# A change to a kernel

A Trainium2 kernel in raw Bass. Each change is traced through the code before it is run; then its result is given, and at the end why.

## The inputs

From the reference program:

~~~python
kernel_name = 'mk_macaron_d1_jaxref_r8_b83ca2'
~~~

The reference program's inputs, by name, type and shape:

~~~text
L0_attn_x: float32 [2, 1024, 256]
L0_attn_wq: float32 [256, 16, 128]
L0_attn_wk: float32 [256, 16, 128]
L0_attn_wv: float32 [256, 16, 128]
L0_attn_wo: float32 [16, 128, 256]
L0_ffn_gate_w: float32 [8, 256]
L0_ffn_w_up: float32 [704, 256]
L0_ffn_w_gate: float32 [704, 256]
L0_ffn_w_down: float32 [256, 704]
L0_ffn_up_A: float32 [8, 16, 256]
L0_ffn_up_B: float32 [8, 704, 16]
L0_ffn_gate_A: float32 [8, 16, 256]
L0_ffn_gate_B: float32 [8, 704, 16]
L0_ffn_down_A: float32 [8, 16, 704]
L0_ffn_down_B: float32 [8, 256, 16]
~~~

## The kernel

This version passes the check below. Parts that the changes do not touch are left out, as marked.

~~~python
from contextlib import ExitStack
import numpy as np
import concourse.bass as bass
from concourse import mybir
ALU = mybir.AluOpType
ACT = mybir.ActivationFunctionType
AX = mybir.AxisListType
F32 = mybir.dt.float32
F32R = mybir.dt.float32r
BF16 = mybir.dt.bfloat16
U32 = mybir.dt.uint32
I32 = mybir.dt.int32
ds = bass.ds
P = 128
BATCH, SEQ, D = 2, 1024, 256
TOKENS = BATCH * SEQ
TILES = TOKENS // P
SEQ_TILES = SEQ // P
KT = D // P
CHUNK = 512
CHUNKS = TOKENS // CHUNK
CT = CHUNK // P
HEADS, HD = 16, 128
PAIRS = HEADS // 2
EXPERTS, RANK, HIDDEN = 8, 16, 704
ER = EXPERTS * RANK
FULL = HIDDEN // P
TAIL = HIDDEN - FULL * P
# ... lines 29 to 34 left out
BASE_TILES = 2 * FULL + 1
LORA_TILES = 2 * FULL + 2
OFF_A = 0
OFF_ROUTE = OFF_A + KT * 2 * ER
OFF_BASE = OFF_ROUTE + KT * EXPERTS
OFF_LORA = OFF_BASE + KT * BASE_TILES * P
OFF_DOWN_A = OFF_LORA + LORA_TILES * P
# ... lines 42 to 58 stand in the diff
STEPS = UNITS * SEQ_TILES
# ... lines 60 to 65 stand in the diff
RAW_OF = {"k": 0, "q": 1, "v": 2, "o": 2}
def tile_groups(i):
    first = 1 - i % 2
# ... lines 69 to 74 left out
def build(nc, x_in, ffn_w, expand_w, attn_w, rope_w, out):
    with ExitStack() as ctx:
        def sem(name):
            return ctx.enter_context(nc.semaphore(name))
        def sbuf(stack, name, shape, dt=F32):
            return stack.enter_context(nc.sbuf_tensor(name, shape, dt))
        x_sb = sbuf(ctx, "x_sb", [P, TILES, D])
        xnT_h = sbuf(ctx, "xnT_h", [P, KT, TOKENS], F32R)
        xnT_l = sbuf(ctx, "xnT_l", [P, KT, TOKENS], F32R)
        ident = sbuf(ctx, "ident", [P, P])
        causal = sbuf(ctx, "causal", [P, SEQ], BF16)
        stats = sbuf(ctx, "stats", [P, 2, CT, 6])
        mean_var = sbuf(ctx, "mean_var", [P, 2, CT, 2])
# ... lines 88 to 107 stand in the diff
            base_gate = sbuf(st, "base_gate", [P, 2, CHUNK])
            up_act = sbuf(st, "up_act", [P, 2, CHUNK])
            hid = sbuf(st, "hid", [P, 2, CHUNK])
            hid_h = sbuf(st, "hid_h", [P, 2, 2, CHUNK], F32R)
# ... lines 112 to 117 left out
            top8 = sbuf(st, "top8", [P, TILES, 8])
            top_at = sbuf(st, "top_at", [P, TILES, 8], U32)
            top_f = sbuf(st, "top_f", [P, TILES, 2])
            expert_i = sbuf(st, "expert_i", [P, EXPERTS], I32)
            expert_f = sbuf(st, "expert_f", [P, EXPERTS])
            part = sbuf(st, "part", [P, 3, 2 * BATCH])
            whole = sbuf(st, "whole", [P, 2, 2 * BATCH])
            route = sbuf(st, "route", [P, TILES, 2])
# ... lines 126 to 137 stand in the diff
            v_l = sbuf(st, "v_l", [P, BATCH, SEQ_TILES, 256], F32R)
# ... lines 139 to 147 stand in the diff
            row_sum = sbuf(st, "row_sum", [P, 4])
            inv_sum = sbuf(st, "inv_sum", [P, 4])
        x_loaded = [sem(f"x_loaded{c}") for c in range(CHUNKS)]
        consts_made = sem("consts_made")
        w_loaded = [sem(f"w_loaded{i}") for i in range(PIECES)]
        expand_loaded = sem("expand_loaded")
# ... lines 154 to 160 stand in the diff
        ln_rstd = sem("ln_rstd")
        xn_ready = sem("xn_ready")
        xn_turned = sem("xn_turned")
        xn_high = sem("xn_high")
        xnT_ready = sem("xnT_ready")
        logitsT_done = sem("logitsT_done")
        logitsT_kept = sem("logitsT_kept")
        logits_ready = sem("logits_ready")
        route_chain = sem("route_chain")
# ... lines 170 to 182 left out
        base_done = sem("base_done")
# ... lines 184 to 206 left out
        wa_ready = {k: sem(f"w{k}_ready") for k in KINDS}
# ... lines 208 to 214 left out
        proj_ready = sem("proj_ready")
        v_done = sem("v_done")
        v_high = sem("v_high")
        v_ready = sem("v_ready")
        scores_done = sem("scores_done")
        max_done = sem("max_done")
        exp_done = sem("exp_done")
# ... lines 222 to 225 left out
        pT_ready = sem("pT_ready")
# ... lines 227 to 230 left out
        y_added = sem("y_added")
        stored = sem("stored")
        def need(eng, semaphore, count):
            if not isinstance(count, int) or count > 0:
                eng.wait_ge(semaphore, count)
        def low(eng, dst, src, high):
            return eng.tensor_tensor(dst, src, high.bitcast(F32), ALU.subtract)
        def logitsT(c):
            return (base_up, base_gate)[c // 2][0:EXPERTS, c % 2, :]
        def rope_low_part(eng, index, u, k):
            eng.wait_ge(proj_high, index + 1)
# ... lines 242 to 247 stand in the diff
            return ds(CHUNK * c, CHUNK)
        def w_a(w, kt, gate):
            at = OFF_A + kt * 2 * ER + gate * ER
            return w[:, at:at + ER]
        def w_route(w, kt):
            at = OFF_ROUTE + kt * EXPERTS
            return w[:, at:at + P]
        def w_base(w, kt, tile):
            at = OFF_BASE + (kt * BASE_TILES + tile) * P
            return w[:, at:at + P]
        def w_lora(w, tile):
            at = OFF_LORA + tile * P
            return w[:, at:at + P]
        def w_down_a(w, m):
            at = OFF_DOWN_A + m * ER
            return w[:, at:at + ER]
        def w_down(w, m):
            at = OFF_DOWN + m * D
# ... lines 266 to 322 left out
        def _(sp):
            def load_ffn():
                for n in range(PIECES):
                    at = slice(n * PIECE, (n + 1) * PIECE)
# ... lines 327 to 337 left out
            for c in range(CHUNKS):
                sp.dma_start(chunk_tiles(c), x_view[c]).then_inc(x_loaded[c], 16)
            load_ffn()
            sp.wait_ge(base_done, BASE_TILES * CHUNKS)
            load(0, "k")
            load(0, "q")
            sp.dma_start(rope[:], rope_w).then_inc(rope_loaded, 16)
            sp.wait_ge(lora_done, 2 * LORA_TILES * CHUNKS - 2 * CHUNKS)
            load(0, "v")
            sp.wait_ge(wa_ready["v"], 1)
# ... lines 348 to 354 stand in the diff
                sp.dma_start(out_view[c], chunk_tiles(c)).then_inc(stored, 16)
            sp.wait_ge(stored, 16 * CHUNKS)
        @block.gpsimd
        def _(pool):
            pool.memset(ident[:], 0.0).then_inc(consts_made, 1)
            pool.memset(causal[:], 0.0).then_inc(consts_made, 1)
            pool.memset(minus_half[:], -0.5).then_inc(consts_made, 1)
# ... lines 362 to 367 left out
            def layer_norm(n, k=0):
                pool.wait_ge(ln_var, n + 1)
                pool.tensor_tensor(rstd[:, k], var_eps[:, k], minus_half[:], ALU.pow).then_inc(ln_rstd, 1)
            def split_ffn(f, n):
                pool.wait_ge(w_high, SPLITS * f + n + 1)
# ... lines 373 to 382 stand in the diff
                for s in range(2):
                    pool.wait_ge(um_high, 4 * g + 3 + s)
                    if s == 0:
                        need(pool, lora_done, 22 * g)
                    low(pool, um_l[:, 2 + s], (up_act, hid)[s][:, 1], um_h[:, 2 + s])\
                        .then_inc(um_ready2, 1)
                for m in range(HT):
                    rows = P if m < FULL else TAIL
                    for j in range(2 if m < FULL else 1):
# ... lines 392 to 394 left out
                        if m == 0 and j == 0 and f == 0 and not first:
                            layer_norm(c + 3)
                    if m < FULL:
# ... lines 398 to 411 stand in the diff
            def rope_sin(index, ch):
                pool.wait_ge(proj_swapped, index + 1)
                need(pool, proj_rot, index)
                pool.tensor_tensor(rot_sin[:], swapped[:], rope[:, 1, 512 * ch:512 * ch + 512], ALU.mult)\
                    .then_inc(proj_sin, 1)
            def attention(p, first, last):
                for t in range(STEPS + (DRAIN_STEPS if last else 0)):
                    q, s = tile_at(p, t - 1)
                    if s < STEPS and not (first and t == 0):
                        n = P * (s % SEQ_TILES + 1)
                        pool.wait_ge(inv_done, STEPS * q + s + 1)
# ... lines 423 to 425 left out
                    side = side_work(p, t, first, last)
                    if side and side[0] == "proj":
                        rope_sin(side[2], side[3] // 2)
# ... lines 429 to 434 stand in the diff
                rope_sin(k, k // 2)
                if k == 0:
                    layer_norm(2 * CHUNKS - 1)
# ... lines 438 to 447 left out
        def _(act):
            def split_ffn(f, n):
                act.wait_ge(w_loaded[n // 2], 16 * (f + 1))
                at = slice(n * SPLIT, (n + 1) * SPLIT)
                act.activation(w_h[:, at], w_in[:, at], ACT.Copy).then_inc(w_high, 1)
# ... lines 453 to 462 stand in the diff
                act.activation(maskT_h[:], ps[:, BU, :], ACT.Copy).then_inc(mask_high, 1)
                for e in range(EX_C2 + 1):
                    act.wait_ge(spread_done, 6 * g + e + 1)
                    act.activation(spread[:, e], ps[:, SPREAD_BANKS[e], :], ACT.Copy).then_inc(spread_kept, 1)
                    for s in ((), (), (), (0,), (1,), (2, 3))[e]:
                        act.wait_ge(um_raw, 4 * g + s + 1)
                        act.activation(um_h[:, s], (up_act, hid)[s % 2][:, s // 2], ACT.Copy).then_inc(um_high, 1)
                for m in range(HT):
                    rows = P if m < FULL else TAIL
                    act.wait_ge(base_done, 11 * g + (2 * m + 1 if m > 0 else 2))
# ... lines 473 to 476 left out
                    act.activation(base_up[0:rows, m % 2], ps[0:rows, BU, :], ACT.Copy).then_inc(base_up_kept, 1)
                    for j in range(2):
                        act.wait_ge(up_summed, 12 * g + 2 * m + j + 1)
                        act.activation(up_act[0:rows, j], up_act[0:rows, j], ACT.Silu).then_inc(up_act_done, 1)
# ... lines 481 to 483 left out
                        act.activation(hid_h[0:rows, m % 2, j], hid[0:rows, j], ACT.Copy).then_inc(hid_high, 1)
                    act.wait_ge(mixed_done, 6 * g + m + 1)
                    act.activation(mixed_h[0:rows, m % 2], mixed[0:rows], ACT.Copy).then_inc(mixed_high, 1)
# ... lines 487 to 505 stand in the diff
            def split_pair(kind, p):
                act.wait_ge(wa_loaded[kind], 16 * (p + 1))
# ... lines 508 to 529 left out
            def attention(p, first, last):
                for t in range(STEPS + (DRAIN_STEPS if last else 0)):
                    tile = tile_of_step(p, t, T_LAG + 1, first)
                    if tile:
# ... lines 534 to 536 left out
                        for n, (slot, count) in enumerate(tile_groups(i)):
                            act.wait_ge(turned, groups_before(q, s) + n + 1)
                            bank = T_BANK + (GROUPS_AT[i] + n) % 2
# ... lines 540 to 546 left out
                    if chunk:
                        u, c, index, _, _ = chunk
                        dst = oA_h[:, 256 * c:256 * c + 256] if u % 2 == 0 else oB_h[:, c % 2]
# ... lines 550 to 554 left out
                    if t < STEPS:
                        view, a, n = score_view(t % 2, t % SEQ_TILES)
                        act.wait_ge(max_done, STEPS * p + t + 1)
                        if not (first and t < 4):
                            act.wait_ge(turned, groups_through(*tile_at(p, t - 4)))
                        act.activation(probs[t % 4][:, 0:a * n].rearrange("p (a n) -> p a n", a=a), view, ACT.Exp,
                                       bias=neg_max[:, t % 4:t % 4 + 1], scale=-1.0,
                                       accum_out=row_sum[:, t % 4:t % 4 + 1]).then_inc(exp_done, 1)
# ... lines 563 to 566 left out
                    if t == 17 and not last:
                        split_pair("v", p + 1)
                    if t == 21 and not last:
# ... lines 570 to 576 stand in the diff
            swap_halves(0, 0)
            for k in range(4):
# ... lines 579 to 588 left out
            attention(PAIRS - 1, False, True)
            ffn(1)
        @block.vector
# ... lines 592 to 599 stand in the diff
                    ins = dve.bn_aggr(mean_var[:, k, tt, :], stats[:, k, tt, :])
# ... lines 601 to 620 stand in the diff
                    dve.wait_ge(route_chain, steps[0])
                def of_batch(b):
                    return slice(b * SEQ_TILES, (b + 1) * SEQ_TILES)
                def logits(tile):
# ... lines 625 to 637 stand in the diff
                for b in range(BATCH):
                    ins = dve.tensor_reduce(part[:, 0, 2 * b:2 * b + 2],
                                            top8[:, of_batch(b), 0:2].rearrange("p t j -> p j t"), AX.X, ALU.max)
# ... lines 641 to 667 left out
            def update_x(g, c, f):
                for k in range(2):
                    dve.wait_ge(out_done, 2 * g + (k + 1))
                    tiles = x_sb[:, ds(CT * c + 2 * k, 2), :].rearrange("p a d -> p (a d)")
                    dve.scalar_tensor_tensor(out=tiles, in0=ps[:, OUT0 + k, :], scalar=0.5, in1=tiles,
                                             op0=ALU.mult, op1=ALU.add).then_inc(x_updated, 1)
            def ffn_chunk(g, c, f, first):
# ... lines 675 to 688 left out
                for m in range(HT):
# ... lines 690 to 727 left out
                    if m == FULL:
                        dve.wait_ge(hid_high, 12 * g + 12)
                        low(dve, hid_l[0:rows, m % 2, 1], hid[0:rows, 1], hid_h[0:rows, m % 2, 1]).then_inc(tail_ready, 1)
                        dve.wait_ge(mixed_high, 6 * g + 6)
                        low(dve, mixed_l[0:rows, m % 2], mixed[0:rows], mixed_h[0:rows, m % 2]).then_inc(tail_ready, 1)
# ... lines 733 to 739 left out
                dve.tensor_tensor(base_gate[:, 0], base_gate[:, 0], base_gate[:, 1], ALU.add).then_inc(dm_raw, 1)
# ... lines 741 to 765 stand in the diff
                    ffn_chunk(c + 4 * f, c, f, False)
                update_x(4 * f + 3, CHUNKS - 1, f)
            def split_pair(kind, p):
                dve.wait_ge(wa_high[kind], p + 1)
                low(dve, wa_l[kind][:].rearrange("p a b -> p (a b)"), w_raw[RAW_OF[kind]][:],
                    wa_h[kind][:].rearrange("p a b -> p (a b)")).then_inc(wa_ready[kind], 1)
# ... lines 772 to 776 left out
            def rope_sum(index, k):
                dve.wait_ge(proj_cos, index + 1)
                dve.wait_ge(proj_sin, index + 1)
                dve.tensor_tensor(rot[:, k % 2], rot[:, k % 2], rot_sin[:], ALU.add).then_inc(proj_rot, 1)
# ... lines 781 to 784 left out
            def invert_sum(p, t, first):
                tile = tile_of_step(p, t, 1, first)
                if tile:
# ... lines 788 to 793 stand in the diff
                    if y:
                        b, c, index, _ = y
                        tiles = x_sb[:, SEQ_TILES * b + 2 * c:SEQ_TILES * b + 2 * c + 2, :].rearrange("p a d -> p (a d)")
                        dve.wait_ge(y_done, index + 1)
                        need(dve, y_added, index - 3)
                        dve.tensor_tensor(tiles, ps[:, MISC_BANK, :], tiles, ALU.add).then_inc(y_added, 1)
# ... lines 800 to 813 left out
                    if tile:
# ... lines 815 to 817 left out
                        for n, (slot, count) in enumerate(tile_groups(i)):
                            dve.wait_ge(pT_high, groups_before(q, s) + n + 1)
                            bank = T_BANK + (GROUPS_AT[i] + n) % 2
# ... lines 821 to 829 left out
                    if chunk:
# ... lines 831 to 834 left out
                        low(dve, l, ps[:, PV_BANK, 0:256], h).then_inc(o_ready, 1)
# ... lines 836 to 839 left out
                    if t == 17 and not last:
                        split_pair("v", p + 1)
                    if t == 21 and not last:
# ... lines 843 to 848 stand in the diff
            dve.wait_ge(rope_loaded, 16)
            rope_cos(0, 0, 0)
            dve.wait_ge(x_updated, 2 * CHUNKS)
            layer_norm_stats(2 * CHUNKS - 1, CHUNKS - 1)
            rope_cos(1, 1, 1)
            rope_sum(0, 0)
            layer_norm(2 * CHUNKS - 1, CHUNKS - 1)
            rope_low_part(dve, 0, 0, 0)
            rope_cos(2, 2, 2)
            rope_sum(1, 1)
            split_pair("v", 0)
# ... lines 860 to 872 left out
        def _(pe):
            def product(dst, w, x, start, stop, skip=False):
                pe.matmul(dst, w[0], x[0], start=start, stop=False, skip_group_check=skip)
                pe.matmul(dst, w[0], x[1], start=False, stop=False, skip_group_check=skip)
# ... lines 877 to 891 stand in the diff
                for kt in range(KT):
                    product(ps[:, LOGIT_BANKS[c], :], (w_route(w_h, kt), w_route(w_l, kt)), xnT(kt, chunk_cols(c)), kt == 0, False)
# ... lines 894 to 901 stand in the diff
                        ins = pe.transpose(ps[:, D1, at:at + EXPERTS], logitsT(c)[:, P * tt:P * tt + P],
                                           ident[0:EXPERTS, 0:EXPERTS])
                ins.then_inc(logits_ready, 1)
            def down_b(g):
                pe.wait_ge(dm_ready, g + 1)
                for tt in range(CT):
                    cols = slice(P * tt, P * tt + P)
                    ins = product(ps[:, OUT0 + tt // 2, D * (tt % 2):D * (tt % 2) + D], (dm_h[:, cols], dm_l[:, cols]),
# ... lines 910 to 926 stand in the diff
                need(pe, base_gate_kept, 12 * g)
# ... lines 928 to 939 stand in the diff
                    if e >= 3:
                        pe.wait_ge(spread_kept, 6 * g + e - 2)
                    pe.matmul(ps[:, bank, :], expand[:, e], maskT_h[:], start=True, stop=False)
                    pe.matmul(ps[:, bank, :], expand[:, e], maskT_l[:], start=False, stop=True).then_inc(spread_done, 1)
# ... lines 944 to 971 left out
                for m in range(HT):
# ... lines 973 to 976 left out
                    if m < FULL:
# ... lines 978 to 985 left out
                        for j in range(2):
                            if m == 0:
# ... lines 988 to 993 stand in the diff
                            if m > 0 or j > 0:
                                pe.wait_ge(gate_summed, 12 * g + 2 * m + j)
                            lora(L1, FULL + m, 2 * j + 1).then_inc(lora_done, 1)
# ... lines 997 to 1000 left out
                    else:
                        base(BU, 2 * FULL)
                        down(m - 2)
                        for j in range(2):
                            pe.wait_ge((up_summed, gate_summed)[j], 12 * g + 2 * m)
                            lora(L0 + j, 2 * FULL, 2 * j, True, False)
                            lora(L0 + j, 2 * FULL + 1, 2 * j + 1, False, True).then_inc(lora_done, 1)
# ... lines 1008 to 1011 left out
                down(HT - 1)
# ... lines 1013 to 1027 stand in the diff
                    ffn_chunk(c + 4 * f, c, f, False)
                down_b(4 * f + 3)
            bank_user = [None]
            def misc_bank_free():
                if bank_user[0]:
                    kind, index = bank_user[0]
                    pe.wait_ge({"proj": proj_swapped, "v": v_ready, "o": y_added}[kind], index + 1)
                else:
                    pe.wait_ge(xnT_ready, KT * 2 * CHUNKS)
            def project(index, u, k, bank=MISC_BANK):
                kind = "kq"[k % 2]
                h, l = wa_h[kind], wa_l[kind]
                head, b, at = u % 2, u // 2, 512 * (k // 2)
                cols = slice(SEQ * b + at, SEQ * b + at + 512)
# ... lines 1042 to 1099 left out
            def weigh(u, c, index, q, s, first_unit):
# ... lines 1101 to 1110 left out
                for slot in range(slots):
                    kt = 2 * c + 1 - slot
# ... lines 1113 to 1116 left out
            def project_out(b, c, index, q):
# ... lines 1118 to 1121 left out
                for half in range(2):
                    at = slice(256 * c + P * half, 256 * c + P * half + P)
# ... lines 1124 to 1130 left out
            def attention(p, first, last):
                bank_user[0] = None if first else ("v", 8 * p + 3)
                for t in range(STEPS + (DRAIN_STEPS if last else 0)):
# ... lines 1134 to 1140 left out
                    if y:
                        project_out(*y)
# ... lines 1143 to 1148 stand in the diff
                    pe.wait_ge(wa_ready["kq"[k]], 1)
                project(k, 0, k, k)
            layer_norm(2 * CHUNKS - 1)
            attention(0, True, False)
            with pe.Fori(1, PAIRS - 1) as p:
                attention(p, False, False)
            attention(PAIRS - 1, False, True)
            ffn(1)
def pack_ffn(gate_w, w_up, w_gate, w_down, up_A, up_B, gate_A, gate_B, down_A, down_B):
# ... lines 1158 to 1165 left out
    up, gate = w_up.T, w_gate.T
    base = np.concatenate([up[:, :cut], gate[:, :cut], up[:, cut:], gate[:, cut:]], axis=1)
# ... lines 1168 to 1219 left out
~~~

## The check

Each version is built for the chip and then run in the instruction-level simulator with its race detector on. The run must end, and the outputs must be finite and agree with the reference within bounds. A version can fail by a data race, a semaphore race, a deadlock, NaN or inf, wrong values, a read of memory that it has not written, or a refusal by the build. The simulator fills memory that was never written with NaN and refuses most reads of bytes that still belong to an earlier tile.

## Change 1, to the kernel above

~~~diff
--- before.py
+++ after.py
@@ -42,17 +42,19 @@
 OFF_DOWN = OFF_DOWN_A + HT * ER
 OFF_DOWN_B = OFF_DOWN + HT * D
 FFN_COLS = OFF_DOWN_B + D
-DVE_SPLITS = 4
+EARLY_SPLITS = 6
 PIECES = 5
 PIECE = FFN_COLS // PIECES
 SPLITS = 2 * PIECES
 SPLIT = FFN_COLS // SPLITS
 assert SPLIT * SPLITS == FFN_COLS
 MASK_ROWS = 4 * EXPERTS
+ROUTE_CHAIN, ROUTE_MAX, ROUTE_SHIFTED, ROUTE_SUMMED = 12, 6, 7, 8
 EX_M1, EX_CM1, EX_M2, EX_CM2, EX_C1, EX_C2 = range(6)
 EX_COLS = 6 * P
 BU, BG, L0, L1, D1, D2, OUT0, OUT1 = range(8)
 SPREAD_BANKS = [BU, D1, D2, BU, D1, D2]
+LN_BANKS = [(BU, BG), (L0, L1), (D1, D2), (OUT0, OUT1)]
 LOGIT_BANKS = [BU, BG, D2, BU]
 T_BANK, PV_BANK, MISC_BANK = 4, 6, 7
 UNITS = 4
@@ -60,6 +62,10 @@
 T_LAG, PV_LAG, OUT_LAG = 2, 5, 8
 ROPE_LAG = 2
 DRAIN_STEPS = OUT_LAG + 1
+EARLY_NORMS = 3
+STATS_AT, STATS_STEP = [-11, -6, 6], [1, 1, 0]
+NORM_AT, TURN_AT = [-1, 2, 7], [2, 3, 8]
+SPLIT_AT, DRAIN_SPLITS = 3, 5
 GROUPS_AT = [0, 1, 2, 3, 4, 6, 8, 10]
 UNIT_GROUPS = 12
 KINDS = ["v", "k", "q", "o"]
@@ -88,20 +94,21 @@
         var_eps = sbuf(ctx, "var_eps", [P, 2, CT])
         rstd = sbuf(ctx, "rstd", [P, 2, CT])
         minus_half = sbuf(ctx, "minus_half", [P, CT])
+        table_scratch = sbuf(ctx, "table_scratch", [P, 1])
         ps = ctx.enter_context(nc.psum_tensor("ps", [P, 8, 512], F32))
         with ExitStack() as st:
             w_in = sbuf(st, "w_in", [P, FFN_COLS])
         with ExitStack() as st:
             w_l = sbuf(st, "w_l", [P, FFN_COLS], F32R)
             expand_raw = sbuf(st, "expand_raw", [P, EX_COLS])
+            xn = sbuf(st, "xn", [P, CT, D])
+            spread = sbuf(st, "spread", [P, 6, CHUNK])
             w_h = sbuf(st, "w_h", [P, FFN_COLS], F32R)
             expand = sbuf(st, "expand", [P, 6, P], F32R)
-            xn = sbuf(st, "xn", [P, CT, D])
             cm = sbuf(st, "cm", [P, TILES, MASK_ROWS])
             cm_pad = sbuf(st, "cm_pad", [P, CT, P])
             maskT_h = sbuf(st, "maskT_h", [P, CHUNK], F32R)
             maskT_l = sbuf(st, "maskT_l", [P, CHUNK], F32R)
-            spread = sbuf(st, "spread", [P, 6, CHUNK])
             um_h = sbuf(st, "um_h", [P, 4, CHUNK], F32R)
             um_l = sbuf(st, "um_l", [P, 4, CHUNK], F32R)
             base_up = sbuf(st, "base_up", [P, 2, CHUNK])
@@ -126,12 +133,17 @@
         with ExitStack() as st:
             rope = sbuf(st, "rope", [P, 2, SEQ])
             w_raw = [sbuf(st, f"w_raw{i}", [P, 512]) for i in range(3)]
-            wa_h = {k: sbuf(st, f"w{k}_h", [P, 2, 256], F32R) for k in KINDS}
-            wa_l = {k: sbuf(st, f"w{k}_l", [P, 2, 256], F32R) for k in KINDS}
+            wa_h = {k: sbuf(st, f"w{k}_h", [P, 2, 256], F32R) for k in "vkq"}
+            wa_l = {k: sbuf(st, f"w{k}_l", [P, 2, 256], F32R) for k in "vkq"}
+            swapped = sbuf(st, "swapped", [P, 512])
+            rot = sbuf(st, "rot", [P, 2, 512])
+            rot_sin = sbuf(st, "rot_sin", [P, 512])
             qT_h = sbuf(st, "qT_h", [P, 2, SEQ], F32R)
             qT_l = sbuf(st, "qT_l", [P, 2, SEQ], F32R)
             kT_h = sbuf(st, "kT_h", [P, 2, SEQ], F32R)
             kT_l = sbuf(st, "kT_l", [P, 2, SEQ], F32R)
+            wa_h["o"] = sbuf(st, "wo_h", [P, 2, 256], F32R)
+            wa_l["o"] = sbuf(st, "wo_l", [P, 2, 256], F32R)
             oA_h = sbuf(st, "oA_h", [P, SEQ], F32R)
             oA_l = sbuf(st, "oA_l", [P, SEQ], F32R)
             v_h = sbuf(st, "v_h", [P, BATCH, SEQ_TILES, 256], F32R)
@@ -139,9 +151,6 @@
             pT_h = [sbuf(st, f"pT_h{i}", [P, 6 + 2 * i, 256], F32R) for i in range(2)]
             pT_l = [sbuf(st, f"pT_l{i}", [P, 6 + 2 * i, 256], F32R) for i in range(2)]
             probs = [sbuf(st, f"probs{i}", [P, P * (SEQ_TILES - 3 + i)]) for i in range(4)]
-            swapped = sbuf(st, "swapped", [P, 512])
-            rot = sbuf(st, "rot", [P, 2, 512])
-            rot_sin = sbuf(st, "rot_sin", [P, 512])
             oB_h = sbuf(st, "oB_h", [P, 2, 256], F32R)
             oB_l = sbuf(st, "oB_l", [P, 2, 256], F32R)
             neg_max = sbuf(st, "neg_max", [P, 4])
@@ -154,7 +163,6 @@
         expand_ready = sem("expand_ready")
         w_high = sem("w_high")
         w_ready = sem("w_ready")
-        w_ready_dve = sem("w_ready_dve")
         ln_stats = sem("ln_stats")
         ln_aggr = sem("ln_aggr")
         ln_var = sem("ln_var")
@@ -242,6 +250,8 @@
             h, l = ((kT_h, kT_l), (qT_h, qT_l))[k % 2]
             cols = slice(512 * (k // 2), 512 * (k // 2) + 512)
             low(eng, l[:, u % 2, cols], rot[:, k % 2], h[:, u % 2, cols]).then_inc(proj_ready, 1)
+        def xn_of(c):
+            return spread[:, 0:2].rearrange("p a (b d) -> p (a b) d", d=D) if c % 2 else xn
         def chunk_tiles(c):
             return x_sb[:, ds(CT * c, CT), :]
         def chunk_cols(c):
@@ -348,7 +358,9 @@
             load(0, "o")
             with sp.Fori(1, PAIRS) as p:
                 load_pair(p)
-            sp.wait_ge(y_added, 8 * PAIRS)
+            sp.wait_ge(proj_ready, UNITS * 4 * PAIRS)
+            sp.wait_ge(v_done, 2 * 4 * PAIRS)
+            sp.wait_ge(wa_ready["o"], PAIRS)
             load_ffn()
             with sp.Fori(0, CHUNKS) as c:
                 sp.wait_ge(x_updated, 2 * c + (2 * CHUNKS + 2))
@@ -373,10 +385,10 @@
                 at = slice(n * SPLIT, (n + 1) * SPLIT)
                 low(pool, w_l[:, at], w_in[:, at], w_h[:, at]).then_inc(w_ready, 1)
             def router(f):
-                pool.wait_ge(route_chain, 10 * f + 4)
+                pool.wait_ge(route_chain, ROUTE_CHAIN * f + ROUTE_MAX)
                 pool.partition_all_reduce(whole[:, 0, :], part[:, 0, :], P, bass.bass_isa.ReduceOp.max)\
                     .then_inc(route_whole, 1)
-                pool.wait_ge(route_chain, 10 * f + 6)
+                pool.wait_ge(route_chain, ROUTE_CHAIN * f + ROUTE_SUMMED)
                 pool.partition_all_reduce(whole[:, 1, :], part[:, 1, :], P, bass.bass_isa.ReduceOp.add)\
                     .then_inc(route_whole, 1)
             def ffn_chunk(g, c, f, first):
@@ -398,14 +410,20 @@
                         pool.wait_ge(mixed_high, 6 * g + m + 1)
                         low(pool, mixed_l[:, m % 2], mixed[:], mixed_h[:, m % 2]).then_inc(mixed_ready, 1)
             def ffn(f):
-                if f == 1:
+                if f == 0:
+                    for c in range(CHUNKS):
+                        layer_norm(c, c % 2)
+                        if c == CHUNKS - 2:
+                            split_ffn(f, 0)
+                else:
+                    layer_norm(2 * CHUNKS + EARLY_NORMS, EARLY_NORMS % 2)
                     pool.wait_ge(y_added, 8 * PAIRS)
                 pool.iota(expert_i[:], pattern=[[1, EXPERTS]], base=0, channel_multiplier=0).then_inc(route_whole, 1)
-                for c in range(CHUNKS):
-                    layer_norm(8 * f + c, c % 2)
-                    for n in ((), (0, 1), (2, 3), range(4, SPLITS - DVE_SPLITS))[c]:
-                        split_ffn(f, n)
+                for n in range(1 if f == 0 else DRAIN_SPLITS, EARLY_SPLITS):
+                    split_ffn(f, n)
                 router(f)
+                for n in range(EARLY_SPLITS, SPLITS):
+                    split_ffn(f, n)
                 ffn_chunk(4 * f, 0, f, True)
                 with pool.Fori(1, CHUNKS) as c:
                     ffn_chunk(c + 4 * f, c, f, False)
@@ -429,6 +447,12 @@
                     turn = rotation_to_end(p, t, first, last)
                     if turn:
                         rope_low_part(pool, turn[2], turn[1], turn[3])
+                    if last:
+                        for c in range(EARLY_NORMS):
+                            if t == STEPS + STATS_AT[c] + CT * STATS_STEP[c] + 1:
+                                layer_norm(2 * CHUNKS + c, c % 2)
+                        if 0 <= t - STEPS - SPLIT_AT - 1 < DRAIN_SPLITS:
+                            split_ffn(1, t - STEPS - SPLIT_AT - 1)
             ffn(0)
             pool.wait_ge(rope_loaded, 16)
             for k in range(4):
@@ -453,10 +477,10 @@
             def keep_logits(f, c):
                 act.wait_ge(logitsT_done, 4 * f + c + 1)
                 act.activation(logitsT(c), ps[0:EXPERTS, LOGIT_BANKS[c], :], ACT.Copy).then_inc(logitsT_kept, 1)
-            def layer_norm_high(n, c):
+            def layer_norm_high(n, c, banks=(OUT0, OUT1)):
                 for kt in range(KT):
                     act.wait_ge(xn_turned, KT * n + (kt + 1))
-                    act.activation(xnT_h[:, kt, chunk_cols(c)], ps[:, OUT0 + kt, :], ACT.Copy)\
+                    act.activation(xnT_h[:, kt, chunk_cols(c)], ps[:, banks[kt], :], ACT.Copy)\
                         .then_inc(xn_high, 1)
             def ffn_chunk(g, c, f, first):
                 act.wait_ge(mask_turned, g + 1)
@@ -487,19 +511,29 @@
                 act.wait_ge(dm_raw, g + 1)
                 act.activation(dm_h[:], base_gate[:, 0], ACT.Copy).then_inc(dm_high, 1)
             def ffn(f):
-                for c in range(CHUNKS):
-                    layer_norm_high(8 * f + c, c)
-                    for n in range(2 * c, 2 * c + 2):
+                if f == 0:
+                    for c in range(CHUNKS):
+                        layer_norm_high(c, c, LN_BANKS[c])
+                        for n in range(2 * c, 2 * c + 2):
+                            split_ffn(f, n)
+                        if c > 0:
+                            keep_logits(f, c - 1)
+                else:
+                    layer_norm_high(2 * CHUNKS + EARLY_NORMS - 1, EARLY_NORMS - 1, LN_BANKS[EARLY_NORMS - 1])
+                    act.wait_ge(y_added, 8 * PAIRS)
+                    for c in range(EARLY_NORMS):
+                        keep_logits(f, c)
+                    for n in range(DRAIN_SPLITS, EARLY_SPLITS):
                         split_ffn(f, n)
-                    if c > 0:
-                        keep_logits(f, c - 1)
-                for n in range(2 * CHUNKS, SPLITS):
+                    layer_norm_high(2 * CHUNKS + EARLY_NORMS, EARLY_NORMS, LN_BANKS[EARLY_NORMS])
+                keep_logits(f, CHUNKS - 1)
+                for n in range(2 * CHUNKS if f == 0 else EARLY_SPLITS, SPLITS):
                     split_ffn(f, n)
-                keep_logits(f, CHUNKS - 1)
                 act.wait_ge(expand_loaded, 16 * (f + 1))
                 act.activation(expand[:].rearrange("p a b -> p (a b)"), expand_raw[:], ACT.Copy).then_inc(expand_ready, 1)
-                act.wait_ge(route_chain, 10 * f + 5)
+                act.wait_ge(route_chain, ROUTE_CHAIN * f + ROUTE_SHIFTED)
                 act.activation(route[:], route[:], ACT.Exp).then_inc(route_exp, 1)
+                act.activation(table_scratch[:], minus_half[:, 0:1], ACT.Silu)
                 ffn_chunk(4 * f, 0, f, True)
                 with act.Fori(1, CHUNKS) as c:
                     ffn_chunk(c + 4 * f, c, f, False)
@@ -570,7 +604,16 @@
                         split_pair("k", p + 1)
                     if t == 23 and not last:
                         split_pair("q", p + 1)
+                    if last:
+                        for c in range(EARLY_NORMS):
+                            if t == STEPS + TURN_AT[c] + 1:
+                                layer_norm_high(2 * CHUNKS + c, c, LN_BANKS[c])
+                        if 0 <= t - STEPS - SPLIT_AT < DRAIN_SPLITS:
+                            if t == STEPS + SPLIT_AT:
+                                act.wait_ge(scores_done, STEPS * PAIRS)
+                            split_ffn(1, t - STEPS - SPLIT_AT)
             ffn(0)
+            act.activation(table_scratch[:], minus_half[:, 0:1], ACT.Exp)
             act.wait_ge(out_done, 2 * CHUNKS)
             for kind in "kq":
                 split_pair(kind, 0)
@@ -592,8 +635,13 @@
         def _(dve):
             def layer_norm_stats(n, c, k=0):
                 for tt in range(CT):
-                    ins = dve.bn_stats(stats[:, k, tt, :], x_sb[:, ds(CT * c + tt, 1), :].rearrange("p a d -> p (a d)"))
-                ins.then_inc(ln_stats, 1)
+                    tile_stats(c, tt, k, tt == CT - 1)
+                aggregate(n, k)
+            def tile_stats(c, tt, k, is_last):
+                ins = dve.bn_stats(stats[:, k, tt, :], x_sb[:, ds(CT * c + tt, 1), :].rearrange("p a d -> p (a d)"))
+                if is_last:
+                    ins.then_inc(ln_stats, 1)
+            def aggregate(n, k):
                 dve.wait_ge(ln_stats, n + 1)
                 dve.nop(nofuse=True)
                 for tt in range(CT):
@@ -601,20 +649,20 @@
                 ins.then_inc(ln_aggr, 1)
                 dve.wait_ge(ln_aggr, n + 1)
                 dve.tensor_scalar(var_eps[:, k], mean_var[:, k, :, 1], EPS, None, ALU.add).then_inc(ln_var, 1)
-            def layer_norm(n, c, k=0):
+            def layer_norm(n, c, k=0, dst=xn, ahead=0):
                 dve.wait_ge(ln_rstd, n + 1)
-                need(dve, xn_turned, KT * n)
+                need(dve, xn_turned, KT * (n - ahead))
                 for tt in range(CT):
-                    ins = dve.tensor_scalar(xn[:, tt, :], x_sb[:, ds(CT * c + tt, 1), :].rearrange("p a d -> p (a d)"),
+                    ins = dve.tensor_scalar(dst[:, tt, :], x_sb[:, ds(CT * c + tt, 1), :].rearrange("p a d -> p (a d)"),
                                             mean_var[:, k, tt, 0:1], rstd[:, k, tt:tt + 1], ALU.subtract, ALU.mult)
                 ins.then_inc(xn_ready, 1)
-            def layer_norm_low(n, c):
+            def layer_norm_low(n, c, banks=(OUT0, OUT1)):
                 for kt in range(KT):
                     dve.wait_ge(xn_high, KT * n + (kt + 1))
-                    low(dve, xnT_l[:, kt, chunk_cols(c)], ps[:, OUT0 + kt, :], xnT_h[:, kt, chunk_cols(c)])\
+                    low(dve, xnT_l[:, kt, chunk_cols(c)], ps[:, banks[kt], :], xnT_h[:, kt, chunk_cols(c)])\
                         .then_inc(xnT_ready, 1)
             def router(f):
-                steps = [10 * f]
+                steps = [ROUTE_CHAIN * f]
                 def link(ins):
                     steps[0] += 1
                     ins.then_inc(route_chain, 1)
@@ -625,13 +673,14 @@
                     return ps[:, D1, EXPERTS * tile:EXPERTS * tile + EXPERTS]
                 def spread_over(v, b):
                     return v[:, None, 2 * b:2 * b + 2].to_broadcast([P, SEQ_TILES, 2])
-                dve.wait_ge(logits_ready, f + 1)
-                for tile in range(TILES):
-                    ins = dve.max(top8[:, tile, :], logits(tile))
-                link(ins)
-                for tile in range(TILES):
-                    ins = dve.max_index(top_at[:, tile, :], top8[:, tile, :], logits(tile))
-                link(ins)
+                for n, tiles in enumerate((range(TILES - CT), range(TILES - CT, TILES))):
+                    dve.wait_ge(logits_ready, 2 * f + n + 1)
+                    for tile in tiles:
+                        ins = dve.max(top8[:, tile, :], logits(tile))
+                    link(ins)
+                    for tile in tiles:
+                        ins = dve.max_index(top_at[:, tile, :], top8[:, tile, :], logits(tile))
+                    link(ins)
                 dve.wait_ge(route_whole, 3 * f + 1)
                 dve.tensor_copy(expert_f[:], expert_i[:])
                 link(dve.tensor_copy(top_f[:], top_at[:, :, 0:2]))
@@ -741,25 +790,27 @@
                 dve.wait_ge(dm_high, g + 1)
                 low(dve, dm_l[:], base_gate[:, 0], dm_h[:]).then_inc(dm_ready, 1)
             def ffn(f):
-                if f == 1:
-                    dve.wait_ge(y_added, 8 * PAIRS)
-                dve.memset(cm_pad[:], 0.0)
-                for c in range(CHUNKS + 1):
-                    if c < CHUNKS:
-                        if f == 0:
+                if f == 0:
+                    dve.memset(cm_pad[:], 0.0)
+                    for c in range(CHUNKS + 1):
+                        if c < CHUNKS:
                             dve.wait_ge(x_loaded[c], 16)
                             if c == 0:
                                 dve.wait_ge(consts_made, 5)
-                        layer_norm_stats(8 * f + c, c, c % 2)
-                    if c > 1:
-                        layer_norm_low(8 * f + c - 2, c - 2)
-                    if c > 0:
-                        layer_norm(8 * f + c - 1, c - 1, (c - 1) % 2)
-                layer_norm_low(8 * f + CHUNKS - 1, CHUNKS - 1)
-                for n in range(SPLITS - DVE_SPLITS, SPLITS):
-                    dve.wait_ge(w_high, SPLITS * f + n + 1)
-                    at = slice(n * SPLIT, (n + 1) * SPLIT)
-                    low(dve, w_l[:, at], w_in[:, at], w_h[:, at]).then_inc(w_ready_dve, 1)
+                            layer_norm_stats(c, c, c % 2)
+                        if c > 0:
+                            layer_norm(c - 1, c - 1, (c - 1) % 2, xn_of(c - 1), min(c - 1, 1))
+                        if c > 1:
+                            layer_norm_low(c - 2, c - 2, LN_BANKS[c - 2])
+                else:
+                    dve.wait_ge(y_added, 8 * PAIRS)
+                    dve.nop(nofuse=True)
+                    last = 2 * CHUNKS + EARLY_NORMS
+                    layer_norm_stats(last, EARLY_NORMS, EARLY_NORMS % 2)
+                    dve.memset(cm_pad[:], 0.0)
+                    layer_norm_low(last - 1, EARLY_NORMS - 1, LN_BANKS[EARLY_NORMS - 1])
+                    layer_norm(last, EARLY_NORMS, EARLY_NORMS % 2, xn_of(EARLY_NORMS), 1)
+                layer_norm_low(8 * f + CHUNKS - 1, CHUNKS - 1, LN_BANKS[CHUNKS - 1])
                 router(f)
                 ffn_chunk(4 * f, 0, f, True)
                 with dve.Fori(1, CHUNKS) as c:
@@ -788,6 +839,25 @@
                     q, s = tile
                     dve.wait_ge(exp_done, STEPS * q + s + 1)
                     dve.reciprocal(inv_sum[:, s % 4:s % 4 + 1], row_sum[:, s % 4:s % 4 + 1]).then_inc(inv_done, 1)
+            def norm_early(n, c, d):
+                k = c % 2
+                if d == STATS_AT[c]:
+                    dve.wait_ge(y_added, 8 * PAIRS - (6, 4, 2)[c])
+                    dve.nop(nofuse=True)
+                for tt in range(CT):
+                    if d == STATS_AT[c] + tt * STATS_STEP[c]:
+                        tile_stats(c, tt, k, tt == CT - 1)
+                if d == STATS_AT[c] + CT * STATS_STEP[c]:
+                    aggregate(n, k)
+                if d == NORM_AT[c]:
+                    if c == 0:
+                        dve.wait_ge(proj_ready, UNITS * 4 * PAIRS)
+                        dve.wait_ge(scores_done, STEPS * PAIRS - SEQ_TILES)
+                    elif c == 1:
+                        dve.wait_ge(scores_done, STEPS * PAIRS)
+                    layer_norm(n, c, k, xn_of(c), min(c, 1))
+                if d == TURN_AT[c] + 1:
+                    layer_norm_low(n, c, LN_BANKS[c])
             def attention(p, first, last):
                 for t in range(STEPS + (DRAIN_STEPS if last else 0)):
                     y = out_of_step(p, t, OUT_LAG + 1, first)
@@ -843,6 +913,9 @@
                         split_pair("k", p + 1)
                     if t == 23 and not last:
                         split_pair("q", p + 1)
+                    if last:
+                        for c in range(EARLY_NORMS):
+                            norm_early(2 * CHUNKS + c, c, t - STEPS)
             ffn(0)
             for kind in "kq":
                 split_pair(kind, 0)
@@ -877,15 +950,16 @@
                 return pe.matmul(dst, w[1], x[0], start=False, stop=stop, skip_group_check=skip)
             def xnT(kt, cols):
                 return xnT_h[:, kt, cols], xnT_l[:, kt, cols]
-            def layer_norm(n):
+            def layer_norm(n, src=xn, banks=(OUT0, OUT1)):
                 pe.wait_ge(xn_ready, n + 1)
                 for kt in range(KT):
-                    need(pe, xnT_ready, KT * n - (KT - 1) + kt)
+                    if banks == (OUT0, OUT1):
+                        need(pe, xnT_ready, KT * n - (KT - 1) + kt)
                     for tt in range(CT):
-                        ins = pe.transpose(ps[:, OUT0 + kt, P * tt:P * tt + P], xn[:, tt, P * kt:P * kt + P], ident[:])
+                        ins = pe.transpose(ps[:, banks[kt], P * tt:P * tt + P], src[:, tt, P * kt:P * kt + P], ident[:])
                     ins.then_inc(xn_turned, 1)
             def router_logits(f, c):
-                pe.wait_ge(w_ready, (SPLITS - DVE_SPLITS) * f + 1)
+                pe.wait_ge(w_ready, SPLITS * f + 1)
                 pe.wait_ge(xnT_ready, KT * (8 * f + c + 1))
                 if c == 3:
                     pe.wait_ge(logitsT_kept, 4 * f + 1)
@@ -894,8 +968,8 @@
                     ins = pe.matmul(ps[:, LOGIT_BANKS[c], :], w_route(w_l, kt), xnT_l[:, kt, chunk_cols(c)], start=False,
                                     stop=(kt == KT - 1))
                 ins.then_inc(logitsT_done, 1)
-            def router(f):
-                for c in range(CHUNKS):
+            def turn_logits(f, chunks):
+                for c in chunks:
                     pe.wait_ge(logitsT_kept, 4 * f + c + 1)
                     for tt in range(CT):
                         at = EXPERTS * (CT * c + tt)
@@ -910,17 +984,24 @@
                                   (w_down_b(w_h), w_down_b(w_l)), False, True, skip=True)
                     if tt % 2 == 1:
                         ins.then_inc(out_done, 1)
-            def low_rank_products(g, c):
+            def low_rank_products(g, c, gates=(0, 1)):
                 need(pe, up_summed, 12 * g)
                 need(pe, gate_summed, 12 * g)
-                for gate in range(2):
+                for gate in gates:
                     for kt in range(KT):
                         ins = product(ps[:, L0 + gate, :], (w_a(w_h, kt, gate), w_a(w_l, kt, gate)),
                                       xnT(kt, chunk_cols(c)), kt == 0, kt == KT - 1)
                     ins.then_inc(low_rank, 1)
             def ffn_chunk(g, c, f, first):
                 cols = chunk_cols(c)
-                if not first:
+                def base(bank, tile):
+                    for kt in range(KT):
+                        ins = product(ps[:, bank, :], (w_base(w_h, kt, tile), w_base(w_l, kt, tile)), xnT(kt, cols),
+                                      kt == 0, kt == KT - 1)
+                    ins.then_inc(base_done, 1)
+                if first:
+                    base(BG, FULL)
+                else:
                     low_rank_products(g, c)
                 pe.wait_ge(cm_padded, g + 1)
                 need(pe, base_up_kept, 6 * g)
@@ -928,12 +1009,8 @@
                 for tt in range(CT):
                     ins = pe.transpose(ps[:, BU, P * tt:P * tt + P], cm_pad[:, tt, :], ident[:])
                 ins.then_inc(mask_turned, 1)
-                def base(bank, tile):
-                    for kt in range(KT):
-                        ins = product(ps[:, bank, :], (w_base(w_h, kt, tile), w_base(w_l, kt, tile)), xnT(kt, cols),
-                                      kt == 0, kt == KT - 1)
-                    ins.then_inc(base_done, 1)
-                base(BG, FULL)
+                if not first:
+                    base(BG, FULL)
                 pe.wait_ge(mask_ready, g + 1)
                 for e in range(EX_C2 + 1):
                     bank = SPREAD_BANKS[e]
@@ -988,6 +1065,8 @@
                                 pe.wait_ge((um_ready1, um_ready2)[j], 2 * g + 2)
                                 if j == 0:
                                     pe.wait_ge(um_raw, 4 * g + 4)
+                            if first and m == 1 and j == 0:
+                                pe.wait_ge(w_ready, SPLITS * (f + 1))
                             if m > 0 or j > 0:
                                 pe.wait_ge(up_summed, 12 * g + 2 * m + j)
                             lora(L0, m, 2 * j).then_inc(lora_done, 1)
@@ -1013,15 +1092,22 @@
             def ffn(f):
                 if f == 0:
                     pe.wait_ge(consts_made, 5)
-                for c in range(CHUNKS):
-                    layer_norm(8 * f + c)
-                    if c > 0:
-                        router_logits(f, c - 1)
+                if f == 0:
+                    for c in range(CHUNKS):
+                        layer_norm(c, xn_of(c), LN_BANKS[c])
+                        if c > 0:
+                            router_logits(f, c - 1)
+                else:
+                    for c in range(EARLY_NORMS):
+                        router_logits(f, c)
+                    pe.wait_ge(y_added, 8 * PAIRS)
+                    layer_norm(2 * CHUNKS + EARLY_NORMS, xn_of(EARLY_NORMS), LN_BANKS[EARLY_NORMS])
+                turn_logits(f, range(CHUNKS - 1))
                 router_logits(f, CHUNKS - 1)
-                low_rank_products(4 * f, 0)
-                router(f)
-                pe.wait_ge(w_ready, (SPLITS - DVE_SPLITS) * (f + 1))
-                pe.wait_ge(w_ready_dve, DVE_SPLITS * (f + 1))
+                low_rank_products(4 * f, 0, (0,))
+                turn_logits(f, range(CHUNKS - 1, CHUNKS))
+                low_rank_products(4 * f, 0, (1,))
+                pe.wait_ge(w_ready, SPLITS * f + EARLY_SPLITS)
                 pe.wait_ge(expand_ready, f + 1)
                 ffn_chunk(4 * f, 0, f, True)
                 with pe.Fori(1, CHUNKS) as c:
@@ -1143,6 +1229,13 @@
                     tile = tile_of_step(p, t, T_LAG, first)
                     if tile:
                         turn(*tile)
+                    for c in range(EARLY_NORMS if last else 0):
+                        if t == STEPS + TURN_AT[c]:
+                            if c == 0:
+                                pe.wait_ge(exp_done, STEPS * PAIRS)
+                            if c == 2:
+                                pe.wait_ge(pT_ready, UNITS * UNIT_GROUPS * PAIRS)
+                            layer_norm(2 * CHUNKS + c, xn_of(c), LN_BANKS[c])
             ffn(0)
             for k in range(4):
                 if k < 2:
~~~

### Trace

1. The hunks, in order.
 - Constants: `EARLY_SPLITS = 6`, `ROUTE_CHAIN = 12`, `LN_BANKS`, and drain-time tables such as `STATS_AT`, `NORM_AT`, `TURN_AT`.
 - SBUF: `table_scratch` is new. `xn` and `spread` move in front of `w_h`. In the attention stack `swapped`, `rot`, `rot_sin` move in front of `qT_h`, and `wo_*` moves behind `kT_l`.
 - Semaphores: `w_ready_dve` goes; Pool does all low splits. `xn_of(c)` alternates `xn` and `spread[:, 0:2]`.
 - SP: the second `load_ffn` waits on `proj_ready`, `v_done`, `wa_ready["o"]` instead of `y_added`.
 - Pool, ACT, DVE, PE: three layer norms and five weight splits of the second FFN run in the attention tail; logits are turned in two parts into bank D1; dummy activations load tables.

2. Route counts. Two max and two max_index links replace one of each, so 4, 5, 6 of 10 become 6, 7, 8 of 12. Pool waits 12f+6 and 12f+8, ACT 12f+7. `turn_logits` is called twice per f, and DVE waits `2 * f + n + 1`. The counts agree.

3. Weight columns. HT is 6 (five full tiles and the tail), so the offsets are ROUTE 512, BASE 528, LORA 3344, DOWN_A 4880, DOWN 5648, DOWN_B 7184, and FFN_COLS = 7440. SPLIT = 744. Split 0 covers both `w_a` and the 128-wide route read, which ends at 648. Six splits reach 4464; base ends at 3344 and LoRA tile FULL+0 ends at 4112. The rest is closed by `pe.wait_ge(w_ready, SPLITS * (f + 1))` at m = 1. Pool is the only incrementer: 0, then 1–5, then 6–9; in f = 1, 0–4, 5, 6–9.

4. First FFN norms. n=1 writes `spread` with ahead 1 and needs xn_turned 2·0. n=2 rewrites `xn` after xn_turned 2, n=3 rewrites `spread` after 4. Each is the turn of the last user of that buffer. The LN banks are disjoint pairs, and logits reuse BU, BG and D2 only after `xnT_ready` of that chunk.

5. Tail timing, STEPS = 32, last t = 40. Under the visible lags, y of the last pair falls at t = 18, 20, 22, 24, 34, 36, 38, 40 if chunk c closes at its odd tile. Stats start at t = 21, 26, 38 and wait for 58, 60, 62 y's, which DVE has issued by then. The third low part would be t = 41, outside the loop; `layer_norm_low(last - 1, ...)` in `ffn(1)` supplies it, and ACT likewise. No cycle appears here.

6. Byte layout, relative to the common base of the consecutive ExitStacks. FFN: `w_l` 0–29760, `expand_raw` –32832, `xn` 32832–36928, `spread` –49216, `w_h` 49216–78976. Attention: `rope` 0–8192, `w_raw` –14336, `wa_h` –20480, `wa_l` –26624, `swapped` –28672, `rot` –32768, `rot_sin` 32768–34816, `qT_h` 34816–43008, `qT_l` –51200, `kT_h` –59392, `kT_l` –67584. So `xn` lies over `rot_sin` and over slot 0 of `qT_h`.

7. Is the tail protected? n=8 into `xn` waits `proj_ready` for all projections and `scores_done` for all but unit 3, which uses slot 1. n=9 into `spread` waits for all scores. ACT writes `w_h` after `scores_done, STEPS * PAIRS`. The SP load reaches only projection buffers, `rot` and the first 64 bytes of `rot_sin`, all read before the counts it waits for. These lines close the tail.

8. Is the other border protected, from FFN 0 into attention? Norm n=7 is still done among the first rotations, on default `dst=xn`. DVE's lines are `rope_cos(1, 1, 1)`, `rope_sum(0, 0)`, `layer_norm(2 * CHUNKS - 1, CHUNKS - 1)`, `rope_low_part(...)`, `rope_cos(2, 2, 2)`, `rope_sum(1, 1)`. In the old layout `w_h` and `expand` preceded `xn`, placing it at 65664–69760, over `oA_h` and `oA_l` (63488–71680), which no rotation writes. That safety is gone.

9. Pool side: `rope_sin(0)`, then `layer_norm(2 * CHUNKS - 1)`, then `rope_sin(1)`. The last waits `proj_swapped` ≥ 2 and `proj_rot` ≥ 1, then writes all of `rot_sin`, 32768–34816. `proj_rot` becomes 1 at `rope_sum(0, 0)`, before DVE writes `xn`. DVE's norm waits ln_rstd 8, which Pool posts before `rope_sin(1)`, and xn_turned 14. Neither wait orders DVE's writes to 32832–34816 against Pool's write to the same bytes.

10. Could `proj_swapped` ≥ 2 come late enough to order them? It is an ACT swap of projection 1. The printed needs of that projection (`project(k, 0, k, k)` and the weights) do not include n=7's `xn_ready`: PE issues `layer_norm(2 * CHUNKS - 1)` after all four projects. The ACT swap lines are left out but untouched, and DVE's next increment after the norm serves projection 0's low part. No printed edge covers the pair.

11. The reading side has the same trouble. PE's transposes of n=7 read `xn` tiles 0 and 1, while `rot_sin` for index 1 lands there and is read by `rope_sum(1, 1)`, which DVE issues after its `xn` writes. Tiles 2 and 3 share bytes with `qT_h[:, 0, 0:512]`, the q result of index 1. So both uses are live at once.

12. A second place: `turn_logits` of chunk 3 writes bank D1 columns 96–127 while DVE may still run `max` on columns 0–95 of D1. PE waits only `logitsT_kept`. The columns are disjoint, but the Trainium skill says that a TensorE write and a VectorE read of one bank and quadrant collide even at different addresses. Low-rank matmuls sit between them, yet nothing orders the two. Whether the detector flags this without overlap in time is open.

13. Dummy activations read `minus_half`, which was made long before, and write a scratch that nobody reads; between two of them ACT passes waits on work that itself waited for ACT's later increments, and these order the writes. Not a concern.

14. Weighing: the D1 overlap in FFN 0 comes first in time and is a possible race. The `xn`/`rot_sin` overlap has two unordered writers on every schedule, with corrupted values behind it. Both are data races, so the forecast is that the race detector stops this version.

Verdict before the run: it fails with a data race (chance of passing: 6 in 100).

### Result

The version failed with a data race.

~~~text
PsumBankConflict: PSUM bank conflict (core 0): PE WRITE(ps) and the earlier DVE READ(ps) both use PSUM bank 4, partitions 0-31, and nothing orders them: the earlier instruction is DVE instruction #85 and engine PE is only synchronized with DVE instructions through #61.
Prior Instruction I-3290 : DVE MaxIndex out=[dt.uint32@top_at_set+88:[[128, 128], [1, 8]]] in=[dt.float32@top8_set+88:[[128, 128], [1, 8]], dt.float32@ps_set+2136:[[4096, 128], [1, 8]]]  update:S[route_chain]++1
Current Instruction I-6466 :  PE Matmult wait:S[logitsT_kept]>=4 out=[dt.float32@ps_set+2144:[[4096, 128], [1, 8]]] in=[dt.float32@ident_set:[[128, 8], [1, 8]], dt.float32@base_gate_set+512:[[1024, 8], [1, 128]]] start_tensor_calc=True stop_tensor_calc=True is_transpose=True tile_size=(32, 128) tile_position=(0, 0) 
~~~

## Trying a fix

Step 12 found the reported fault: `MaxIndex` (DVE #85) still reads `top8` tiles through bank 4, which is `D1`, while the chunk 3 transpose waits only for `logitsT_kept` >= 4. A wait on the two `route_chain` links of the first pass is due. Steps 8 to 11 found the `xn` overlap, mended here as well.

~~~diff
--- before.py
+++ after.py
@@ -251,4 +251,6 @@
             cols = slice(512 * (k // 2), 512 * (k // 2) + 512)
             low(eng, l[:, u % 2, cols], rot[:, k % 2], h[:, u % 2, cols]).then_inc(proj_ready, 1)
+        def border_xn():
+            return probs[3][:].rearrange("p (a d) -> p a d", d=D)
         def xn_of(c):
             return spread[:, 0:2].rearrange("p a (b d) -> p (a b) d", d=D) if c % 2 else xn
@@ -926,5 +928,5 @@
             rope_cos(1, 1, 1)
             rope_sum(0, 0)
-            layer_norm(2 * CHUNKS - 1, CHUNKS - 1)
+            layer_norm(2 * CHUNKS - 1, CHUNKS - 1, dst=border_xn())
             rope_low_part(dve, 0, 0, 0)
             rope_cos(2, 2, 2)
@@ -1106,4 +1108,5 @@
                 router_logits(f, CHUNKS - 1)
                 low_rank_products(4 * f, 0, (0,))
+                pe.wait_ge(route_chain, ROUTE_CHAIN * f + 2)
                 turn_logits(f, range(CHUNKS - 1, CHUNKS))
                 low_rank_products(4 * f, 0, (1,))
@@ -1242,5 +1245,5 @@
                     pe.wait_ge(wa_ready["kq"[k]], 1)
                 project(k, 0, k, k)
-            layer_norm(2 * CHUNKS - 1)
+            layer_norm(2 * CHUNKS - 1, border_xn())
             attention(0, True, False)
             with pe.Fori(1, PAIRS - 1) as p:
~~~

The first `max` and `max_index` pass needs only `logits_ready` 2f+1, already posted, so the new PE wait cannot close a cycle, and later links follow the counted ones. `probs[3]` holds exactly 4 x 256 floats; its first exponential follows scores that PE issues after the norm's transposes, and `out_done` closes the FFN's uses of those bytes. Left-out readers and unordered pairs hidden behind the first message remain the risk, so passing is likelier than not. Chance of passing: 68 in 100.

The patched version passed the check.

The run confirms that the patched version passes the check; it was not run on a chip. The patch cures the reported conflict: both passes over tiles 0 to 11 end before chunk 3 turns in `D1`. What `MaxIndex` reads through bank 4 is the logits; `top8` lies in SBUF, contrary to the wording of the try. It gives up that overlap, and gate 1's products queue behind the wait. That `out_done` closes all earlier uses of the `probs[3]` bytes is partly a guess at left-out lines. No run tested either hunk alone.

## Why change 1 failed

The deciding rule, in the message and in the Trainium skill's PSUM page, is that a TensorE write and a VectorE read of one bank and quadrant, with nothing to order them, conflict even at disjoint columns. Before the change one `logits_ready` followed all transposes, so no read met a later turn.

On a chip, overlap in time raises `PSUM_COLLISION` and can spoil DVE's read; in the failing version nothing prevents it, though whether it occurs was not run.

The trace in hindsight. Step 12 names the reported conflict, with DVE's `max` where the message has `MaxIndex`. Step 14 puts it first in time, calls it "a possible race" and then counts both overlaps as data races. The result settles step 12's open doubt: the checker objects because nothing orders the pair, without needing an overlap in time.

The overlap of steps 8 to 11 recounts correctly and likely was a second race, but the failing run stopped earlier, so no message showed it. The patched version does not have it, since norm n=7 goes through `probs[3]`. Step 5's y times rested on the assumption that chunk c closes at its odd tile, and step 10 noted that the swap's lines are left out, so "on every schedule" in step 14 claims more than the printed code shows.

To carry over. When one completion signal is split so that a reader can start early, check whether later writes by another engine still go to the PSUM bank and quadrant being read, even at other columns, and whether anything orders them after the read.
